# A change to a kernel

A Trainium2 kernel in Tile. Each change is traced through the code before it is run; then its result is given, and at the end why.

## The inputs

From the reference program:

~~~python
kernel_name = 'mk_gnn_resnorm_d1_gnn_r16_466f2a'
~~~

The reference program's inputs, by name, type and shape:

~~~text
x: float32 [3125, 128]
src: int32 [100000]
dst: int32 [100000]
edge_type_5: int32 [100000]
L0_gnn_W_Q: float32 [5, 8, 128, 16]
L0_gnn_W_K: float32 [5, 8, 128, 16]
L0_gnn_W_V: float32 [5, 8, 128, 16]
L0_gnn_attn_bias: float32 [5, 8]
L0_gnn_out_proj_w: float32 [128, 128]
L0_gnn_out_proj_b: float32 [128]
L0_gnn_ln_gamma: float32 [128]
L0_gnn_ln_beta: float32 [128]
~~~

## The kernel

This version passes the check below. Parts that the changes do not touch are left out, as marked.

~~~python
from contextlib import ExitStack
import concourse.bass as bass
import concourse.tile as tile
from concourse import mybir
from concourse._compat import with_exitstack
from concourse.masks import make_identity
F32 = mybir.dt.float32
BF16 = mybir.dt.bfloat16
I32 = mybir.dt.int32
AF = mybir.ActivationFunctionType
ALU = mybir.AluOpType
AX = mybir.AxisListType
PSUM = bass.MemoryType.PSUM
DRAM = bass.MemoryType.DRAM
P = 128
N = 3125
NT = 25
NP = NT * P
R = 5
HEADS = 8
HD = 16
H = 128
E = 100000
C = 782
EP = P * C
NROW = R * NP
QW = H + HEADS
KVW = 2 * H
SW = H + 2 * HEADS
J = 34
NG = C // J
LN_EPS = 1e-5
BIG = 1e30
NEG4 = -4e9
GE = 512
T = GE // P
NGR = -(-E // GE)
HG = 99
HR = NGR - HG
GP = NGR * GE
WN = 25
WR = WN * R
CATCH_UP = ()
RH = 3
D = 64
LW = HEADS + 1
PW = H + HEADS
FAR = 4000
AHEAD = 2
LAG = 8
LAG_H = 7
HALVED = 0
SR = 250
NSR = E // SR
SB = P * E // N // SR
SPAD = 5
QB = 3
KVB = 22
HELD = 21
KVA = 9
@with_exitstack
def gnn_kernel(
    ctx: ExitStack,
# ... lines 64 to 77 left out
):
    nc = tc.nc
    flag = ctx.enter_context(tc.tile_pool(name="flag", bufs=1))
    n_bad_i = flag.tile([1, 1], I32, name="n_bad_i")
# ... lines 82 to 91 left out
def slack(n):
    n = min(n, N)
    e = E * n / N
    return int(5.0 * max(e * (1 - e / E), 0.0) ** 0.5) + 16 if 0 < n < N else 0
def full_at(n, more=0):
    last = E // N * n + slack(n) + more
    return -(-min(E, last) // GE) - 1 if n < N else NGR - 1
def block_of(g, ends=tuple(P * (b + 1) for b in range(NT))):
    return min(
        b for b, n in enumerate(ends)
        if n >= N or E // N * n - slack(n) >= min(E, (g + 1) * GE)
    )
NF = NT - 1 - HALVED
MB = [(P * b, P * (b + 1), None) for b in range(NF)]
for b in range(NF, NT):
    MB += [(n, min(n + P // 2, N), b) for n in range(P * b, min(P * (b + 1), N), P // 2)]
MEND = tuple(n for _, n, _ in MB)
NM = len(MB)
def windowed_path(
    tc, n_bad_i, x, src, dst, edge_type, w_q, w_k, w_v, attn_bias, out_w, out_b, gamma, beta, out
):
    nc = tc.nc
    ctx = ExitStack()
    const = ctx.enter_context(tc.tile_pool(name="const", bufs=1))
    dram = ctx.enter_context(tc.tile_pool(name="dram", bufs=1, space=DRAM))
    kv_d = dram.tile([((NT - 1) * P + 64) * R, KVW], F32, name="kv_d")
    q_d = dram.tile([NP * R, 3 * H], BF16, name="q_d")
    m_d = dram.tile([NP * R, 3 * HEADS], BF16, name="m_d")
    lg_d = dram.tile([GP, LW], F32, name="lg_d")
    key_d = dram.tile([NGR, GE], BF16, name="key_d")
    def keep(name, shape, dt=F32):
        return const.tile(shape, dt, name=name)
# ... lines 124 to 141 left out
    def buffers(those):
        for i in those:
            kvs_[i] = ctx.enter_context(tc.tile_pool(name=f"kvp{i}", bufs=1)).tile(
                [P, T, KVW], F32, name=f"kv{i}"
            )
    at_once = range(KVA)
    buffers(at_once)
    ahead = ctx.enter_context(tc.tile_pool(name="ahead", bufs=3))
    pre = ExitStack()
    load = pre.enter_context(tc.tile_pool(name="load", bufs=1))
    pps = pre.enter_context(tc.tile_pool(name="pps", bufs=1, space=PSUM))
    work = pre.enter_context(tc.tile_pool(name="work", bufs=2))
    full = (NT - 1) * P
    xn = load.tile([P, NT, H], F32, name="xn")
    nc.vector.memset(xn[:, NT - 1, :], 0.0)
    nc.sync.dma_start(xn[:, :4, :], x[: 4 * P].rearrange("(i p) h -> p i h", p=P))
    fr = load.tile([1, NGR + NSR], I32, name="fr")
# ... lines 159 to 169 left out
    wn = load.tile([3 * R * HEADS, H * HD], F32, name="wn")
# ... lines 171 to 179 left out
    lr = load.tile([1, NGR], I32, name="lr")
# ... lines 181 to 186 left out
    base = load.tile([HG, 2], I32, name="base")
    ident = keep("ident", [P, P])
    make_identity(nc, ident)
    def iota(name, pattern, n, base=0, mult=0, dt=F32, pool=const):
        t = pool.tile([P, n], dt, name=name)
        nc.gpsimd.iota(
            t, pattern=pattern, base=base, channel_multiplier=mult,
            allow_small_or_imprecise_dtypes=True,
        )
        return t
    node = iota("node", [[P, NT]], NT, mult=1)
    row_of = iota("row_of", [[0, 1]], 1, mult=1)
    row_at = iota("row_at", [[1, P]], P)
    step = iota("step", [[1, P]], P, mult=-1, pool=load)
    slot = iota("slot", [[1, D]], D)
# ... lines 202 to 212 left out
    nextp = load.tile([P, P], F32, name="nextp")
    nc.vector.tensor_scalar(nextp, step, -1.0, None, op0=ALU.is_equal)
    wrap = load.tile([P, P], F32, name="wrap")
# ... lines 216 to 221 left out
    off = load.tile([1, NT], F32, name="off")
    cap = load.tile([P, NM], F32, name="cap")
# ... lines 224 to 227 left out
    off_h = load.tile([P, NT], F32, name="off_h")
    for b in range(NF, NT - 1):
        nc.gpsimd.memset(off_h[:, b : b + 1], float(slack(P * b + P // 2)))
    warm = load.tile([1, 1], F32, name="warm")
    nc.scalar.copy(warm, eps_t[0:1, :])
    for n in range(8):
        busy = pps.tile([P, 4, P], F32, name="busy", tag="pr", bufs=4)
# ... lines 235 to 239 left out
    for d0 in range(0, HD, 4):
        wp = pps.tile([P, 4, 3, R, HEADS], F32, name="wp", tag="wp", bufs=2)
        for d in range(4):
# ... lines 243 to 245 left out
            )
        copy = nc.vector.tensor_copy if d0 % 8 == 0 else nc.scalar.copy
        for s, to in enumerate((kv_to[:, 0], kv_to[:, 1], q_to)):
            copy(to[:, :, :, d0 : d0 + 4], wp[:, :, s].rearrange("h d r k -> h r k d"))
    def load_rows(name, a, pad):
        t = load.tile([HG, 2, GE], I32, name=name)
        nc.vector.memset(t[:, 1, :], pad)
        nc.scalar.dma_start(t[:, 0, :], a[: HG * GE].rearrange("(g i) -> g i", i=GE))
        nc.scalar.dma_start(
            t[: HR - 1, 1, :], a[HG * GE : (NGR - 1) * GE].rearrange("(g i) -> g i", i=GE)
        )
        rest = E - (NGR - 1) * GE
        nc.scalar.dma_start(
            t[HR - 1 : HR, 1, :rest], a[(NGR - 1) * GE :].rearrange("(g i) -> g i", g=1)
        )
        return t
    dst_r = load_rows("dst_r", dst, FAR)
    typ_r = load_rows("typ_r", edge_type, 0)
    src_r = load_rows("src_r", src, 0)
    firsts = load.tile([P, (NT + 2) * SB], F32, name="firsts")
    nc.vector.memset(firsts[:, :SPAD], -1.0)
    nc.vector.memset(firsts[:, SPAD + NSR :], float(FAR))
    frf = load.tile([1, NGR + NSR], F32, name="frf")
    def begins():
        nc.vector.tensor_copy(frf, fr)
        fp = pps.tile([P, NSR], F32, name="fp", tag="tr", bufs=2)
        nc.tensor.matmul(fp, ones[0:1, :], frf[:, NGR:], start=True, stop=True)
        nc.vector.tensor_copy(firsts[:, SPAD : SPAD + NSR], fp)
    nodes = load.tile([1, NGR - 1], F32, name="nodes")
    def windows_a():
        nc.vector.tensor_copy(first, frf[:, :NGR])
        nc.vector.tensor_scalar_mul(first5, frf[:, :NGR], float(R))
        nc.vector.tensor_tensor(
            nodes, frf[:, 1:NGR], frf[:, : NGR - 1], op=ALU.subtract
        )
    def windows_b():
        fp = pps.tile([P, NGR - 1], F32, name="fp", tag="tr", bufs=2)
        nc.tensor.matmul(fp, ones[0:1, :], nodes, start=True, stop=True)
        shift = load.tile([P, NGR - 1], F32, name="shift")
        nc.vector.tensor_scalar(shift, fp, float(R), row_of, op0=ALU.mult, op1=ALU.subtract)
        nc.vector.tensor_tensor(
            carried[:, 1:, :], shift[:, :, None].to_broadcast([P, NGR - 1, R]),
            less_r[:, None, :].to_broadcast([P, NGR - 1, R]), op=ALU.is_equal,
        )
    grp = load.tile([P, NT], F32, name="grp")
    grp_i = load.tile([P, NT], I32, name="grp_i")
    nodeh = load.tile([P, NT], F32, name="nodeh")
    nc.vector.tensor_scalar_add(nodeh, node, -0.5)
    into = load.tile([P, NT], F32, name="into")
    live = {}
    def window(g, table, engine):
        return nc.values_load(
            table[0:1, g : g + 1],
            engines=[engine],
            min_val=0,
            max_val=(N - 1) * (R if table is first5 else 1),
            skip_runtime_bounds_check_because="destinations are nodes",
        )
    SPE, ACTE = mybir.EngineType.SP, mybir.EngineType.Activation
    def fetch_keys(g):
        kt = ahead.tile([P, T, P], BF16, name="kt")
        nc.sync.dma_start(kt.rearrange("w t p -> w (t p)"), key_d[g].partition_broadcast(P))
        live["kt", g] = kt
    def fetch_q(g):
        qw = ahead.tile([P, 3, H], BF16, name="qw")
        f = window(g, first5, SPE)
        nc.sync.dma_start(qw.rearrange("w s h -> w (s h)"), q_d[bass.ds(f, P), :])
        live["qw", g] = qw
    kept = {}
    def turn(b):
        tp = pps.tile([P, P], F32, name="tp", tag="tr", bufs=2)
        nc.tensor.transpose(tp, xn[:, b, :], ident)
        if b < QB:
            kept[b] = xT = load.tile([P, P], F32, name=f"xT{b}")
        else:
            xT = work.tile([P, P], F32, name="xT", bufs=4)
        nc.vector.tensor_copy(xT, tp)
        return xT
    def table(b, xT):
        n_ = P if b < NT - 1 else 64
        kvs = work.tile([P, R * 2, H], F32, name="kvs", bufs=3)
        wf = wkv.rearrange("h r s c -> h (r s) c")
        for n, (c0, c1) in enumerate(((0, 4), (4, 8), (8, 10))):
            pr = pps.tile([P, 4, H], F32, name="pr", tag="pr", bufs=4)
# ... lines 330 to 332 left out
            if n != 1:
                nc.scalar.copy(kvs[:, c0:c1, :], pr[:, : c1 - c0, :])
            else:
                nc.vector.tensor_copy(kvs[:, c0:c1, :], pr[:, : c1 - c0, :])
        nc.sync.dma_start(
# ... lines 338 to 340 left out
    def rows_of():
        less = load.tile([P, NT, 3, SB], F32, name="less")
        rows = firsts.rearrange("p (b s) -> p b s", s=SB)
        for i in range(3):
            nc.vector.tensor_tensor(
                less[:, :, i, :], rows[:, i : i + NT, :],
                node[:, :, None].to_broadcast([P, NT, SB]), op=ALU.is_lt,
            )
        nc.vector.tensor_reduce(grp, less.rearrange("p b i s -> p b (i s)"), AX.X, ALU.add)
        nc.vector.tensor_tensor(grp, grp, row0, op=ALU.add)
        nc.vector.tensor_scalar(grp, grp, 0.0, None, op0=ALU.max)
        nc.vector.tensor_copy(grp_i, grp)
    def in_row(b):
        dr = work.tile([P, SR], I32, name="dr", bufs=8)
        nc.gpsimd.indirect_dma_start(
            out=dr, out_offset=None, in_=dst.rearrange("(g i) -> g i", i=SR),
            in_offset=bass.IndirectOffsetOnAxis(ap=grp_i[:, b : b + 1], axis=0),
        )
        return dr
    def count(b, dr):
        sign = work.tile([P, SR], F32, name="sign")
        nc.scalar.activation(
            sign, dr, AF.Sign, bias=nodeh[:, b : b + 1], scale=-1.0,
            accum_out=into[:, b : b + 1],
        )
    kvrow = load.tile([HG, 2, GE], F32, name="kvrow")
    keyr = load.tile([HG, 2, GE], F32, name="keyr")
    typr = load.tile([HG, 2, GE], F32, name="typr")
    def keys_a():
        nc.vector.tensor_copy(base, dst_r[:, :, 0])
        basef = load.tile([HG, 2], F32, name="basef")
        nc.vector.tensor_copy(basef, base)
        for s in range(2):
            nc.vector.tensor_scalar(
                keyr[:, s, :], dst_r[:, s, :], basef[:, s : s + 1], float(R),
                op0=ALU.subtract, op1=ALU.mult,
            )
    def keys_b():
        nc.vector.tensor_tensor(keyr, keyr, typ_r, op=ALU.add)
        keyb = load.tile([HG, 2, T, P], BF16, name="keyb")
        nc.vector.tensor_copy(keyb, keyr.rearrange("g s (p t) -> g s t p", t=T))
        nc.scalar.dma_start(key_d[:HG, :], keyb[:, 0].rearrange("g t p -> g (t p)"))
        for p0, p1 in ((0, HR - 1), (HR - 1, HR)):
            nc.scalar.dma_start(
                key_d[HG + p0 : HG + p1, :], keyb[p0:p1, 1].rearrange("g t p -> g (t p)")
            )
    def keys_c():
        nc.vector.scalar_tensor_tensor(
            kvrow.rearrange("g s i -> g (s i)"), src_r.rearrange("g s i -> g (s i)"), float(R),
            typ_r.rearrange("g s i -> g (s i)"), op0=ALU.mult, op1=ALU.add,
        )
        nc.scalar.activation(typr, typ_r, AF.Identity, bias=1.0)
    def along(a, s, put):
        ep = pps.tile([P, T, HG], F32, name="ep", tag="wp", bufs=2)
        for t in range(T):
            nc.tensor.transpose(ep[:, t, :], a[:, s, t::T], ident[:HG, :HG])
        n = HR if s else HG
        put(ep[:, :, :n], slice(s * HG, s * HG + n))
    def put_idx(ep, g):
        nc.vector.tensor_copy(idx[:, :, g], ep)
    def put_key(ep, g):
        nc.scalar.mul(nkey[:, :, g], ep, -1.0)
    def put_typ(ep, g):
        nc.scalar.copy(typ1[:, :, g], ep)
    def sorted_rows():
        srt = load.tile([HG, 2, GE], BF16, name="srt")
        nc.vector.tensor_tensor(
            srt[:, :, : GE - 1], dst_r[:, :, : GE - 1], dst_r[:, :, 1:], op=ALU.is_gt
        )
        nc.vector.tensor_reduce(vio[:HG, 0:1], srt[:, :, : GE - 1], AX.XY, ALU.add)
    def sorted_ends():
        lrf = load.tile([1, 2, NGR], F32, name="lrf")
        nc.vector.tensor_copy(lrf[:, 0, :], lr)
        nc.vector.tensor_tensor(lrf[:, 1, :], lrf[:, 0, :], frf[:, :NGR], op=ALU.subtract)
        nc.vector.tensor_scalar(
            lrf[:, 1, :], lrf[:, 1, :], float(WN - 1), None, op0=ALU.is_gt, op1=ALU.add,
            accum_out=vio[0:1, 1:2],
        )
        nc.vector.tensor_tensor(
            lrf[:, 1, : NGR - 1], lrf[:, 0, : NGR - 1], frf[:, 1:NGR], op=ALU.is_gt
        )
        nc.vector.tensor_reduce(vio[0:1, 2:3], lrf[:, 1, : NGR - 1], AX.X, ALU.add)
    begin = load.tile([P, NT + 1], F32, name="begin")
    degs = load.tile([P, NT], F32, name="degs")
    def starts():
        nc.vector.memset(begin[:, NT:], float(E))
        nc.vector.tensor_scalar(into, into, 0.5, SR / 2, op0=ALU.mult, op1=ALU.add)
        nc.vector.scalar_tensor_tensor(
            begin[:, :NT], grp, float(SR), into, op0=ALU.mult, op1=ALU.add
        )
        nc.vector.tensor_tensor(start_i[:, :NF], begin[:, :NF], cap[:, :NF], op=ALU.min)
        endp = pps.tile([P, NT], F32, name="endp", tag="tr", bufs=2)
        nc.tensor.matmul(endp, nextp, begin[:, :NT], start=True, stop=False)
        nc.tensor.matmul(endp, wrap, begin[:, 1:], start=False, stop=True)
        nc.vector.tensor_tensor(degs, endp, begin[:, :NT], op=ALU.subtract)
        nc.vector.tensor_copy(deg[:, :NF], degs[:, :NF])
    def halves():
        hp = pps.tile([P, 2, 2, NT - NF], F32, name="hp", tag="tr", bufs=2)
        for h in range(2):
            twice = load.tile([P, 2, P // 2], F32, name=f"twice{h}")
# ... lines 441 to 449 left out
        for i, to in enumerate((start_i, deg)):
            for h in range(2):
# ... lines 452 to 454 left out
                if i:
                    nc.vector.tensor_copy(to[:, NF + h :: 2], hp[:, i, h, :m])
                else:
                    nc.vector.tensor_tensor(
                        to[:, NF + h :: 2], hp[:, i, h, :m], cap[:, NF + h :: 2], op=ALU.min
                    )
    def checks():
        many = load.tile([P, NT], F32, name="many")
# ... lines 463 to 465 left out
        dev = load.tile([1, 2, NT], F32, name="dev")
        nc.vector.tensor_tensor(dev[:, 0, :], begin[0:1, :NT], mid[0:1, :], op=ALU.subtract)
        nc.vector.tensor_scalar_mul(dev[:, 1, :], dev[:, 0, :], -1.0)
        nc.vector.tensor_tensor(dev[:, 0, :], dev[:, 0, :], dev[:, 1, :], op=ALU.max)
        nc.vector.tensor_tensor(dev[:, 0, :], dev[:, 0, :], off, op=ALU.is_gt)
        if NF < NT - 1:
            half = slice(P // 2, P // 2 + 1)
            devh = load.tile([P, 2, NT - 1 - NF], F32, name="devh")
# ... lines 474 to 478 left out
            nc.vector.tensor_scalar_mul(dh[:, 1, :], dh[:, 0, :], -1.0)
            nc.vector.tensor_tensor(dh[:, 0, :], dh[:, 0, :], dh[:, 1, :], op=ALU.max)
            nc.vector.tensor_tensor(dh[:, 0, :], dh[:, 0, :], off_h[half, NF : NT - 1], op=ALU.is_gt)
            nc.vector.tensor_reduce(vio[half, 1:2], dh[:, 0, :], AX.X, ALU.add)
        dsum = load.tile([1, 1], F32, name="dsum")
        nc.vector.tensor_reduce(dsum, dev[:, 0, :], AX.X, ALU.add)
        nc.vector.tensor_tensor(vio[0:1, 2:3], vio[0:1, 2:3], dsum, op=ALU.add)
        vp = pps.tile([P, 4], F32, name="vp", tag="tr", bufs=2)
# ... lines 487 to 489 left out
    ow = load.tile([P, H], F32, name="ow")
    def small_loads():
        nc.scalar.dma_start(beta_t, beta.partition_broadcast(P))
        nc.scalar.dma_start(gamma_t, gamma.partition_broadcast(P))
        nc.scalar.dma_start(ow, out_w)
        nc.scalar.dma_start(bias4, attn_bias.partition_broadcast(P))
        nc.scalar.dma_start(lift, out_b.rearrange("(o h) -> o h", o=1))
    def small():
        nc.vector.tensor_scalar_mul(bias4, bias4, 4.0)
        for h in range(2):
            nc.vector.tensor_copy(
                bias_h[h * P // 2 : (h + 1) * P // 2],
                bias4[h * P // 2 : (h + 1) * P // 2, :, h * HEADS // 2 : (h + 1) * HEADS // 2],
            )
        nc.vector.tensor_tensor(lift, lift, beta_t[0:1, :], op=ALU.subtract)
        op_ = pps.tile([P, P], F32, name="op_", tag="tr", bufs=2)
        nc.tensor.transpose(op_, ow, ident)
        nc.scalar.copy(out_wT, op_)
    def first_queries(b):
        q3 = work.tile([P, R, 3, H], BF16, name="q3s", bufs=QB)
        parts = []
        for c0, c1 in ((0, 3), (3, R)):
            pr = pps.tile([P, 4, H], F32, name="pr", tag="pr", bufs=4)[:, : c1 - c0, :]
            nc.tensor.matmul(pr, kept[b], wq[:, c0:c1, :], start=True, stop=True)
            nc.scalar.copy(q3[:, c0:c1, 0, :], pr)
            rem = work.tile([P, 3, H], F32, name="rem", bufs=2)[:, : c1 - c0, :]
# ... lines 516 to 524 left out
    def no_maxima():
        nc.scalar.dma_start(
            m_d.rearrange("(p a) c -> p (a c)", p=P), oT.bitcast(BF16)[:, : NT * R * 3 * HEADS]
        )
# ... lines 529 to 575 left out
    ps = ctx.enter_context(tc.tile_pool(name="ps", bufs=2, space=PSUM))
    buffers(i for i in range(KVB) if i not in at_once)
    hold = ctx.enter_context(tc.tile_pool(name="hold", bufs=HELD))
    flow = ctx.enter_context(tc.tile_pool(name="flow", bufs=2))
    late_flow = ctx.enter_context(tc.tile_pool(name="late_flow", bufs=2))
    def gather(g):
        kv = kvs_[g % KVB]
        for t in range(T):
            nc.gpsimd.indirect_dma_start(
                out=kv[:, t, :], out_offset=None, in_=kv_d[:, :],
                in_offset=bass.IndirectOffsetOnAxis(ap=idx[:, t, g : g + 1], axis=0),
            )
    def fetch_x(name, b):
        n = min(P, N - b * P)
        xb = flow.tile([P, H], F32, name=name, bufs=2 if name == "xq" else 3)
        if n < P:
            nc.vector.memset(xb, 0.0)
        nc.sync.dma_start(xb[:n], x[b * P : b * P + n, :])
        live[name, b] = xb
    def turn_q(b):
        tp = ps.tile([P, P], F32, name="tp", tag="fin", bufs=1)
        nc.tensor.transpose(tp, live.pop(("xq", b)), ident)
        live["tp"] = tp
    def turned(b):
        live["xT", b] = xT = flow.tile([P, P], F32, name="xTq", bufs=1)
        nc.scalar.copy(xT, live.pop("tp"))
        live["q3", b] = flow.tile([P, R, 3, H], BF16, name="q3", bufs=1)
    def queries(b, c0, c1):
        pr = ps.tile([P, c1 - c0, H], F32, name="prq", tag="fin", bufs=1)
        nc.tensor.matmul(pr, live["xT", b], wq[:, c0:c1, :], start=True, stop=True)
        live["pr"] = pr, live["q3", b][:, c0:c1], c1 - c0
    def first_part():
        pr, q3, n = live["pr"]
        nc.scalar.copy(q3[:, :, 0, :], pr)
    def remainder():
        pr, q3, n = live.pop("pr")
        rem = flow.tile([P, 3, H], F32, name="rem", bufs=1)
        nc.vector.tensor_tensor(rem[:, :n], pr, q3[:, :, 0, :], op=ALU.subtract)
        live["rem"] = rem[:, :n], q3
    def second_part():
        rem, q3 = live["rem"]
        nc.scalar.copy(q3[:, :, 1, :], rem)
    def third_part():
        rem, q3 = live.pop("rem")
        nc.vector.tensor_tensor(q3[:, :, 2, :], rem, q3[:, :, 1, :], op=ALU.subtract)
    def store_q(b):
        live.pop(("xT", b))
        nc.sync.dma_start(
            q_d[b * P * R : (b + 1) * P * R, :].rearrange("(p r) c -> p (r c)", r=R),
            live.pop(("q3", b)).rearrange("p r s h -> p (r s h)"),
        )
    def spot(g):
        hot = hold.tile([WR, T, P], BF16, name="hot")
        nc.vector.tensor_scalar(hot, live.pop(("kt", g))[:WR], row_of[:WR], None, op0=ALU.is_equal)
        live["hot", g] = hot
    def spread_q(g):
        hot, qw = live["hot", g], live.pop(("qw", g))
        qe = ps.tile([P, T, H], F32, name="qe")
        for t in range(T):
            for s in range(3):
                nc.tensor.matmul(
                    qe[:, t, :], hot[:, t, :], qw[:WR, s, :], start=(s == 0), stop=(s == 2)
                )
        live["qe", g] = qe
    def types(g):
        lg = hold.tile([P, T, LW], F32, name="lg")
        nc.scalar.copy(lg[:, :, HEADS], typ1[:, :, g])
        live["lg", g] = lg
    def logits(g):
        kv, lg = kvs_[g % KVB], live["lg", g]
        prod = flow.tile([P, T, H], F32, name="prod", bufs=1)
        nc.vector.tensor_tensor(prod, kv[:, :, :H], live.pop(("qe", g)), op=ALU.mult)
        nc.vector.tensor_reduce(
            lg[:, :, :HEADS], prod.rearrange("p t (k d) -> p t k d", d=HD), AX.X, ALU.add
        )
    def store_logits(g):
        nc.sync.dma_start(
            lg_d[g * GE : (g + 1) * GE, :].rearrange("(p t) c -> p (t c)", t=T),
            live["lg", g].rearrange("p t c -> p (t c)"),
        )
    def maxima_load(b):
        ell = late_flow.tile([P, D, LW], F32, name="ell", bufs=1)
        nc.gpsimd.indirect_dma_start(
            out=ell.rearrange("p s c -> p (s c)"), out_offset=None,
            in_=lg_d[: (full_at(MEND[b], D) + 1) * GE, :],
            in_offset=bass.IndirectOffsetOnAxis(ap=start_i[:, b : b + 1], axis=0),
        )
        live["ell", b] = ell
    def maxima(b, c0, c1):
        whole = MB[b][2] is None
        nh = HEADS if whole else HEADS // 2
        if c0 == 0:
            ell = live.pop(("ell", b))
            by_head = ps.tile([P, HEADS, D], F32, name="by_head", bufs=1)[:, :nh]
            if whole:
                nc.scalar.copy(by_head, ell[:, :, :HEADS].rearrange("p s k -> p k s"))
            else:
                for h in range(2):
                    at = slice(h * P // 2, (h + 1) * P // 2)
# ... lines 675 to 677 left out
            mine = late_flow.tile([P, D], F32, name="mine", bufs=1)
# ... lines 679 to 681 left out
            mx = late_flow.tile([P, R, HEADS], F32, name="mx", bufs=1)
            mx = mx.rearrange("p r k -> p (r k)")[:, : R * nh].rearrange("p (r k) -> p r k", k=nh)
            live["max", b] = by_head, mine, mx
        by_head, mine, mx = live["max", b]
        n = c1 - c0
        shut = late_flow.tile([P, R, D], F32, name="shut", bufs=1)
# ... lines 688 to 691 left out
        wl = late_flow.tile([P, RH * HEADS, D], F32, name="wl", tag="wl", bufs=1)
# ... lines 693 to 698 left out
        )
        nc.vector.tensor_reduce(mx[:, c0:c1], wl, AX.X, ALU.max)
        if c1 < R:
            return
        live.pop(("max", b))
        bias = bias4 if whole else bias_h
        nc.vector.tensor_tensor(mx, mx, bias, op=ALU.add)
        nc.vector.scalar_tensor_tensor(mx, mx, NEG4, bias, op0=ALU.max, op1=ALU.subtract)
        m3 = late_flow.tile([P, R, 2, 3, HEADS // 2], BF16, name="m3")
        if whole:
            mxs = mx.rearrange("p r (h k) -> p r h k", h=2)
        else:
            m3, mxs = m3[:, :, :1], mx[:, :, None, :]
        nc.vector.tensor_copy(m3[:, :, :, 0, :], mxs)
# ... lines 713 to 716 left out
    def store_m(b):
        n0, n1, part = MB[b]
        m3 = live.pop(("m3", b))
        to = m_d[n0 * R : (n0 + (P if part is None else P // 2)) * R, :]
        if part is None:
            nc.sync.dma_start(
                to.rearrange("(p r) c -> p (r c)", r=R), m3.rearrange("p r h s k -> p (r h s k)")
            )
        else:
            to = to.rearrange("(p r) (h c) -> h p r c", r=R, h=2)
            for h in range(2):
# ... lines 728 to 731 left out
    def fetch_m(g):
        mw = late_flow.tile([P, 2, 3, HEADS // 2], BF16, name="mw", bufs=4)
        f = window(g, first5, SPE)
        nc.sync.dma_start(mw.rearrange("w h s k -> w (h s k)"), m_d[bass.ds(f, P), :])
        live["mw", g] = mw
    def spread_m(g, times):
        me = ps.tile([P, T, times, 2, HEADS // 2], F32, name="me", tag="me")
        hot, mw = live.pop(("hot", g)), live.pop(("mw", g))
        for t in range(T):
            for s in range(3):
                nc.tensor.matmul(
                    me[:, t], hot[:, t, :],
                    mw[:WR, None, :, s, :].to_broadcast([WR, times, 2, HEADS // 2]),
                    start=(s == 0), stop=(s == 2),
                )
        live["mde", g] = me[:, :, 0].rearrange("p t h k -> p t (h k)")
    def less_max(g):
        mde = live["mde", g]
        nc.vector.tensor_tensor(mde, live.pop(("lg", g))[:, :, :HEADS], mde, op=ALU.subtract)
    def exps(g):
        mde = live["mde", g]
        nc.scalar.activation(mde, mde, AF.Exp, scale=0.25)
    def weigh(g):
        wv, kv = late_flow.tile([P, T, PW], F32, name="wv"), kvs_[g % KVB]
        live["wv", g] = wv
        nc.vector.tensor_tensor(
            wv[:, :, :H].rearrange("p t (k d) -> p t k d", d=HD),
            kv[:, :, H:].rearrange("p t (k d) -> p t k d", d=HD),
            live["mde", g][:, :, :, None].to_broadcast([P, T, HEADS, HD]),
            op=ALU.mult,
        )
    def weights(g):
        nc.scalar.copy(live["wv", g][:, :, H:], live.pop(("mde", g)))
    def places(g, on_dve):
        at = late_flow.tile([P, T, WR], F32, name="at", bufs=3)
        for t in range(T):
            if t < on_dve:
# ... lines 769 to 771 left out
                )
            else:
                nc.scalar.activation(
                    at[:, t, :], row_at[:, :WR], AF.Abs, bias=nkey[:, t, g : g + 1], scale=1.0
# ... lines 776 to 778 left out
    def sums(g, done):
        both = ps.tile([P, PW + WN], F32, name="pp")
# ... lines 781 to 795 left out
    def carry(g):
        if g < NGR - 1:
            pt = late_flow.tile([WR, PW], F32, name="pt")
            nc.scalar.copy(pt, live["pp", g])
            live["pt", g] = pt
    def norm(g):
        pp = live.pop(("pp", g))
        den = late_flow.tile([WR, HEADS], F32, name="den", bufs=1)
        nc.vector.tensor_scalar_add(den, pp[:, H:], 1e-12)
        nc.vector.reciprocal(den, den)
        o5 = late_flow.tile([WR, H], F32, name="o5")
        nc.vector.tensor_tensor(
            o5.rearrange("p (k d) -> p k d", d=HD),
            pp[:, :H].rearrange("p (k d) -> p k d", d=HD),
            den[:, :, None].to_broadcast([WR, HEADS, HD]),
            op=ALU.mult,
        )
        live["o5", g] = o5
    def by_node(g):
        f = window(g, first, ACTE)
        nc.scalar.copy(oT[:, bass.ds(f, WN)], live.pop(("op", g)))
    def project(b):
        n = min(P, N - b * P)
        pj = ps.tile([P, H], F32, name="pj", tag="fin", bufs=1)
        nc.tensor.matmul(pj[:n], oT[:, b * P : b * P + n], out_wT, start=True, stop=False)
        nc.tensor.matmul(pj[:n], ones[0:1, :n], lift, start=False, stop=True)
        live["pj", b] = pj
    def pair():
        return late_flow.tile([P, 2, nc.vector.BN_AGGR_DIM], F32, name="mv", bufs=4)
    def moments(mv, h, n):
        stats = late_flow.tile([P, nc.vector.BN_STATS_DIM], F32, name="stats")
        nc.vector.bn_stats(stats[:n], h)
        nc.vector.bn_aggr(mv[:n], stats[:n])
    def residual(b):
        n = min(P, N - b * P)
        if ("mv", b) not in live:
            live["mv", b] = pair()
            nc.vector.memset(live["mv", b], 0.0)
        xb = live["xr", b]
        nc.vector.tensor_tensor(xb[:n], xb[:n], beta_t[:n], op=ALU.add)
        h = late_flow.tile([P, H], F32, name="h", bufs=3)
        nc.vector.tensor_tensor(h[:n], live.pop(("pj", b))[:n], xb[:n], op=ALU.add)
        moments(live["mv", b][:, 0, :], h[:n], n)
        live["h", b] = h
    def roots(b):
        sd = late_flow.tile([P, 2], F32, name="sd")
        nc.scalar.activation(sd, live["mv", b][:, :, 1], AF.Sqrt, bias=eps_t, scale=1.0)
        live["sd", b] = sd
    def norms(b):
        sd, mv = live.pop(("sd", b)), live.pop(("mv", b))
        nc.vector.reciprocal(sd, sd)
        if b < NT:
            n = min(P, N - b * P)
            h = live.pop(("h", b))
            nc.vector.scalar_tensor_tensor(
                h[:n], h[:n], mv[:n, 0, 0:1], gamma_t[:n], op0=ALU.subtract, op1=ALU.mult
            )
            y = late_flow.tile([P, H], F32, name="y")
            nc.vector.scalar_tensor_tensor(
                y[:n], h[:n], sd[:n, 0:1], live.pop(("xr", b))[:n], op0=ALU.mult, op1=ALU.add
            )
            if ("mv", b + 1) not in live:
                live["mv", b + 1] = pair()
                nc.vector.memset(live["mv", b + 1], 0.0)
            nxt = live["mv", b + 1]
            moments(nxt[:, 1, :], y[:n], n)
            live["y", b] = y
        if b:
            n = min(P, N - (b - 1) * P)
            z = late_flow.tile([P, H], F32, name="z")
            nc.vector.tensor_scalar(
                z[:n], live.pop(("y", b - 1))[:n], mv[:n, 1, 0:1], sd[:n, 1:2],
                op0=ALU.subtract, op1=ALU.mult,
            )
            live["z", b - 1] = z
    def store_z(b):
        n = min(P, N - b * P)
        nc.sync.dma_start(out[b * P : b * P + n, :], live.pop(("z", b))[:n, :])
    step_of, n = {}, 0
    for g in range(NGR):
        step_of[g] = n
        n += 2 if g in CATCH_UP else 1
    group_at = {k: g for g, k in step_of.items()}
    final = step_of[NGR - 1]
    def lag(b):
        return LAG if MB[b][2] is None else LAG_H
    full_step = [step_of[full_at(n, D)] for n in MEND]
    ready = [full_step[b] + lag(b) for b in range(NM)]
    at_k, k = {}, 0
    for v in range(NGR):
        k = max(k + 1, ready[block_of(v, MEND)])
        at_k[v] = k
    v_at = {k: v for v, k in at_k.items()}
    last_k = at_k[NGR - 1]
    done_at = {b: at_k[full_at(P * (b + 1))] + 4 for b in range(NT)}
    for b in range(1, NT):
        done_at[b] = max(done_at[b], done_at[b - 1] + 1)
    root_at = {b: d + 2 for b, d in done_at.items()}
    for b in range(NT):
        if final - 1 <= root_at[b] <= last_k:
            root_at[b] = max(last_k, root_at[b - 1]) + 1
    root_at[NT] = root_at[NT - 1] + 2
    norm_at = {b: r + (r < final - 1) for b, r in root_at.items()}
    q_from = []
    for b in range(NT):
        f = step_of[min(g for g in range(NGR) if min(block_of(g) + 1, NT - 1) >= b)] - 10
        while any(f <= d <= f + 2 for d in done_at.values()):
            f -= 1
        q_from.append(f)
# ... lines 905 to 908 left out
    for k in range(-2, root_at[NT] + 2):
# ... lines 910 to 914 left out
        if -2 in q_step:
            fetch_x("xq", q_step[-2])
        for b in range(NT):
            if done_at[b] - 1 == k:
                fetch_x("xr", b)
            if norm_at[b + 1] + 1 == k:
# ... lines 921 to 926 left out
        for u in range(NGR):
            if max(at_k[u] - 3, ready[block_of(u, MEND)] - 2) == k:
                fetch_m(u)
        while gathered < NGR - 1 and step_of[gathered + 1] <= k + (AHEAD if k < final - 16 else 1):
            gathered += 1
            gather(gathered)
        for b in range(NM):
            if full_step[b] + 1 == k:
                maxima_load(b)
        for b in range(NT):
            if done_at[b] + 1 == k:
                residual(b)
        if v_at.get(k - 4) is not None:
            by_node(v_at[k - 4])
        if v_at.get(k - 2) is not None:
            carry(v_at[k - 2])
        if 1 in q_step:
# ... lines 944 to 948 left out
        if v_at.get(k + 1) is not None:
            spread_m(v_at[k + 1], 8 if k + 1 in group_at else 12)
        if v_at.get(k - 1) is not None or v_at.get(k - 3) is not None:
            sums(v_at.get(k - 1), v_at.get(k - 3))
# ... lines 953 to 960 left out
            weights(v)
        if k + 1 in group_at:
            types(group_at[k + 1])
        if v_at.get(k - 2) is not None:
            norm(v_at[k - 2])
        if g is not None:
            logits(g)
            store_logits(g)
        if k + 2 in group_at:
            spot(group_at[k + 2])
        if v_at.get(k + 1) is not None:
            places(v_at[k + 1], 2 if k >= final - 1 else 0)
        if 3 in q_step or 4 in q_step:
            third_part()
        if 2 in q_step or 3 in q_step:
            remainder()
        for b in range(NM):
# ... lines 978 to 982 left out
            if ready[b] - 4 == k:
                maxima(b, 4 if whole else 0, R)
        for b in range(NT):
            if done_at[b] == k:
                project(b)
        for b in range(NT + 1):
            if root_at[b] == k:
                roots(b)
            if norm_at[b] == k:
# ... lines 992 to 1016 left out
):
    nc = tc.nc
    const = ctx.enter_context(tc.tile_pool(name="const", bufs=1))
    dram = ctx.enter_context(tc.tile_pool(name="dram", bufs=1, space=DRAM))
    ps = ctx.enter_context(tc.tile_pool(name="ps", bufs=1, space=PSUM))
    q_tab = dram.tile([NROW + 1, QW], F32, name="q_tab")
    kv_tab = dram.tile([NROW + 1, KVW], F32, name="kv_tab")
    presorted = dram.tile([EP, 2], I32, name="presorted")
    by_pair = dram.tile([EP, 2], I32, name="by_pair")
    states = dram.tile([EP + 1, SW], F32, name="states")
    edges = ctx.enter_context(tc.tile_pool(name="edges", bufs=1))
    pay = edges.tile([P, C, 2], I32, name="pay")
    pos = edges.tile([P, C], F32, name="pos")
    pos_i = edges.tile([P, C], I32, name="pos_i")
    ones_c = edges.tile([P, C], F32, name="ones_c")
    nc.vector.memset(ones_c, 1.0)
    load_ctx = ExitStack()
    load = load_ctx.enter_context(tc.tile_pool(name="load", bufs=1))
    def load_edges(name, a, pad):
        t = load.tile([P, C], I32, name=name)
        nc.vector.memset(t, pad)
        for p0, p1 in ((0, 112), (112, 127)):
            rows = a[p0 * C : p1 * C]
            nc.sync.dma_start(t[p0:p1, :], rows.rearrange("(p c) -> p c", c=C))
        rest = E - 127 * C
        nc.sync.dma_start(t[127:128, :rest], a[127 * C : E].rearrange("(p c) -> p c", p=1))
        return t
    dst_t = load_edges("dst_t", dst, 0)
    typ_t = load_edges("typ_t", edge_type, R)
    src_t = load_edges("src_t", src, 0)
    x_t = const.tile([P, NT, H], F32, name="x_t")
# ... lines 1048 to 1051 left out
    ident = const.tile([P, P], F32, name="ident")
    make_identity(nc, ident)
    step_i = const.tile([P, P], I32, name="step_i")
    nc.gpsimd.iota(step_i, pattern=[[1, P]], base=0, channel_multiplier=-1)
    lane = const.tile([P, P], BF16, name="lane")
# ... lines 1057 to 1059 left out
    row0 = const.tile([P, 1], F32, name="row0")
# ... lines 1061 to 1067 left out
    before = const.tile([P, P], F32, name="before")
    nc.vector.tensor_scalar(before, step_i, 0.0, None, op0=ALU.is_gt)
    upto = const.tile([P, P], F32, name="upto")
    nc.vector.tensor_scalar(upto, step_i, 0.0, None, op0=ALU.is_ge)
    ones = const.tile([P, P], F32, name="ones")
    nc.vector.memset(ones, 1.0)
    zeros = const.tile([1, KVW], F32, name="zeros")
# ... lines 1075 to 1084 left out
    def scatter(table, group):
        for j in range(C):
            st = nc.gpsimd.indirect_dma_start(
                out=table[:, :],
                out_offset=bass.IndirectOffsetOnAxis(ap=pos_i[:, j : j + 1], axis=0),
                in_=pay[:, j, :],
                in_offset=None,
            )
            tc.declare_no_dep(st.ins, group=group, reason="every edge has a row of its own")
            tc.add_to_no_dep_group(group, st.ins)
    digit = load.tile([P, C], I32, name="digit")
    here = load.tile([P, C], F32, name="here")
    run = load.tile([P, C], F32, name="run")
    off = load.tile([P, 1], F32, name="off")
    so_far = load.tile([P, 1], F32, name="so_far")
    value = load.tile([P, 1], F32, name="value")
    def rank_by_digit(n_values):
# ... lines 1102 to 1104 left out
        with tc.For_i(0, n_values, 1):
            nc.vector.tensor_scalar(here, digit, value, None, op0=ALU.is_equal)
            nc.vector.tensor_tensor_scan(run, ones_c, here, 0.0, op0=ALU.mult, op1=ALU.add)
            both = ps.tile([P, 2], F32, name="small", tag="small", bufs=2)
# ... lines 1109 to 1124 left out
    gamma_t = const.tile([P, H], F32, name="gamma_t")
    nc.sync.dma_start(gamma_t, gamma.partition_broadcast(P))
    beta_t = const.tile([P, H], F32, name="beta_t")
    nc.sync.dma_start(beta_t, beta.partition_broadcast(P))
    out_b_t = const.tile([P, H], F32, name="out_b_t")
    nc.sync.dma_start(out_b_t, out_b.partition_broadcast(P))
    eps_t = const.tile([P, 1], F32, name="eps_t")
    nc.vector.memset(eps_t, LN_EPS)
    def transposed(in_, name):
        t = ps.tile([P, P], F32, name=name, tag="tr", bufs=2)
        nc.tensor.transpose(t, in_, ident)
        return t
    out_wT = const.tile([P, H], F32, name="out_wT")
    with tc.tile_pool(name="proj", bufs=2) as proj:
        w = proj.tile([P, 3 * R, H], F32, name="w", bufs=1)
# ... lines 1140 to 1145 left out
        bias4 = proj.tile([P, R, HEADS], F32, name="bias4", bufs=1)
        nc.scalar.dma_start(bias4, attn_bias.partition_broadcast(P))
        nc.vector.tensor_scalar_mul(bias4, bias4, 4.0)
        ow = proj.tile([P, H], F32, name="ow", bufs=1)
# ... lines 1150 to 1153 left out
        for i in range(NT):
            xT = proj.tile([P, P], F32, name="xT")
            nc.vector.tensor_copy(xT, transposed(x_t[:, i, :], "xT_ps"))
            qs = proj.tile([P, R, QW], F32, name="qs")
            kvs = proj.tile([P, R, 2, H], F32, name="kvs")
            kvf = kvs.rearrange("p r s h -> p (r s) h")
            for n, (b0, b1) in enumerate(((0, 4), (4, 7), (7, 11), (11, 15))):
                pr = ps.tile([P, 4, H], F32, name="pr", bufs=3)
# ... lines 1162 to 1167 left out
                elif n == 2:
                    nc.scalar.copy(kvf[:, 2:6, :], pr)
                else:
                    nc.vector.tensor_copy(kvf[:, 6:10, :], pr)
            nc.vector.tensor_copy(qs[:, :, H:], bias4)
            nc.sync.dma_start(q_rows[i * P : (i + 1) * P], qs)
            nc.sync.dma_start(kv_rows[i * P : (i + 1) * P], kvs.rearrange("p r s h -> p r (s h)"))
    last_i = const.tile([P, P], I32, name="last_i")
    with tc.tile_pool(name="hist", bufs=2) as hist:
        digit_i = hist.tile([P, 2, C], I32, name="digit_i", bufs=1)
        nc.vector.tensor_scalar(digit_i[:, 0, :], pay[:, :, 1], P - 1, None, op0=ALU.bitwise_and)
        nc.vector.tensor_scalar(digit_i[:, 1, :], pay[:, :, 1], 7, None, op0=ALU.arith_shift_right)
        digits = hist.tile([P, 2, C], BF16, name="digits", bufs=1)
        nc.vector.tensor_copy(digits, digit_i)
        table = ps.tile([P, P], F32, name="table", tag="acc")
        for g in range(NG):
            hot = hist.tile([P, 2, J, P], BF16, name="hot")
# ... lines 1185 to 1199 left out
        n_edges = hist.tile([P, P], F32, name="n_edges", bufs=1)
        nc.vector.tensor_copy(n_edges, table)
        ends = ps.tile([P, 2, P], F32, name="ends", tag="acc")
        nc.tensor.matmul(ends[:, 0, :], upto, n_edges, start=True, stop=True)
        nc.tensor.matmul(ends[:, 1, :], ones, n_edges, start=True, stop=True)
        first = hist.tile([P, P + 1], F32, name="first", bufs=1)
# ... lines 1206 to 1210 left out
        last = hist.tile([P, P], F32, name="last", bufs=1)
# ... lines 1212 to 1214 left out
    idx = edges.tile([P, C, 2], I32, name="idx")
    nc.sync.dma_start(idx, by_pair.rearrange("(p c) w -> p c w", c=C))
    reset = edges.tile([P, C], F32, name="reset")
# ... lines 1218 to 1220 left out
    trail = const.tile([P, SW], F32, name="trail")
    state_rows = states[:EP].rearrange("(p c) w -> p c w", c=C)
    with tc.tile_pool(name="flow", bufs=2) as flow:
        old = None
        for g in range(NG):
            j0 = g * J
            q = flow.tile([P, J, QW], F32, name="q")
            kv = flow.tile([P, J, KVW], F32, name="kv")
# ... lines 1229 to 1238 left out
            st = flow.tile([P, J, SW], F32, name="st")
# ... lines 1240 to 1243 left out
            lg = flow.tile([P, J, HEADS], F32, name="lg")
# ... lines 1245 to 1248 left out
            for k in range(HEADS):
                nc.vector.tensor_tensor_scan(
                    m[:, :, k],
                    rs,
                    lg[:, :, k],
                    0.0 if old is None else old[:, J - 1, H + HEADS + k : H + HEADS + k + 1],
                    op0=ALU.add,
                    op1=ALU.max,
                )
            nc.vector.tensor_scalar_max(m, m, NEG4)
            ex = flow.tile([P, 2, J, HEADS], F32, name="ex")
            nc.vector.tensor_tensor(ex[:, 1], lg, m, op=ALU.subtract)
            if old is None:
                nc.vector.memset(ex[:, 0, 0, :], 0.0)
            else:
                nc.vector.tensor_tensor(
                    ex[:, 0, 0, :], old[:, J - 1, H + HEADS :], m[:, 0, :], op=ALU.subtract
# ... lines 1266 to 1283 left out
            for c in range(H + HEADS):
                k = c // HD if c < H else c - H
                nc.vector.tensor_tensor_scan(
                    st[:, :, c],
                    ex[:, 0, :, k],
                    st[:, :, c],
                    0.0 if old is None else old[:, J - 1, c : c + 1],
                    op0=ALU.mult,
                    op1=ALU.add,
# ... lines 1293 to 1296 left out
    with tc.tile_pool(name="carry", bufs=1) as carry:
        key0 = carry.tile([P, 1], F32, name="key0")
        nc.vector.tensor_copy(key0, idx[:, 0, 1:2])
        key1 = carry.tile([P, 1], F32, name="key1")
        nc.vector.tensor_copy(key1, idx[:, C - 1, 1:2])
        same = carry.tile([P, P], F32, name="same")
# ... lines 1303 to 1310 left out
        shut = carry.tile([P, P], F32, name="shut")
# ... lines 1312 to 1315 left out
        wide = carry.tile([P, HEADS, P], F32, name="wide")
# ... lines 1317 to 1319 left out
        cm = carry.tile([P, HEADS], F32, name="cm")
        nc.vector.tensor_reduce(cm, wide, AX.X, ALU.max)
        part = carry.tile([P, HEADS, P], F32, name="part")
        for k in range(HEADS):
            row = transposed(cm[:, k : k + 1].to_broadcast([P, P]), "cm_row")
            nc.vector.tensor_scalar(
                part[:, k, :], row, tm[:, k : k + 1], 0.0, op0=ALU.subtract, op1=ALU.max
            )
        nc.scalar.activation(part, part, AF.Exp, scale=-0.25)
# ... lines 1329 to 1331 left out
        came = ps.tile([P, H + HEADS], F32, name="came", tag="acc")
# ... lines 1333 to 1337 left out
        lead = carry.tile([P, C], F32, name="lead")
        nc.vector.tensor_scalar(lead, idx[:, :, 1], key0, None, op0=ALU.is_equal)
        end = carry.tile([P, 1], F32, name="end")
        nc.vector.tensor_reduce(end, lead, AX.X, ALU.add)
        end_i = carry.tile([P, 1], I32, name="end_i")
        nc.vector.tensor_tensor(end_i, end, row0, op=ALU.add)
        got = carry.tile([P, SW], F32, name="got")
# ... lines 1345 to 1350 left out
        new = carry.tile([P, SW], F32, name="new")
        nm = new[:, H + HEADS :]
        nc.vector.tensor_tensor(nm, got[:, H + HEADS :], cm, op=ALU.max)
        f = carry.tile([P, 2, HEADS], F32, name="f")
        nc.vector.tensor_tensor(f[:, 0, :], got[:, H + HEADS :], nm, op=ALU.subtract)
        nc.vector.tensor_tensor(f[:, 1, :], cm, nm, op=ALU.subtract)
        nc.scalar.activation(f, f, AF.Exp, scale=0.25)
        add = carry.tile([P, H + HEADS], F32, name="add")
# ... lines 1359 to 1375 left out
    with tc.tile_pool(name="node", bufs=3) as node:
        def normed(y, h):
            stats = node.tile([P, nc.vector.BN_STATS_DIM], F32, name="stats")
            nc.vector.bn_stats(stats, h)
            mv = node.tile([P, nc.vector.BN_AGGR_DIM], F32, name="mv")
            nc.vector.bn_aggr(mv, stats)
            sd = node.tile([P, 1], F32, name="sd")
            nc.scalar.activation(sd, mv[:, 1:2], AF.Sqrt, bias=eps_t, scale=1.0)
            nc.vector.reciprocal(sd, sd)
            nc.vector.tensor_scalar(y, h, mv[:, 0:1], sd, op0=ALU.subtract, op1=ALU.mult)
        for i in range(NT):
            sg = node.tile([P, R, SW], F32, name="sg")
# ... lines 1388 to 1395 left out
            den = node.tile([P, R, HEADS], F32, name="den")
            nc.vector.tensor_scalar_add(den, sg[:, :, H : H + HEADS], 1e-12)
            nc.vector.reciprocal(den, den)
            o5 = node.tile([P, R, HEADS, HD], F32, name="o5")
# ... lines 1400 to 1406 left out
            o = node.tile([P, H], F32, name="o")
            nc.vector.tensor_reduce(o, o5.rearrange("p r k d -> p (k d) r"), AX.X, ALU.add)
            oT = node.tile([P, P], F32, name="oT")
            nc.scalar.copy(oT, transposed(o, "o_ps"))
            pj = ps.tile([P, H], F32, name="pj", tag="pr", bufs=3)
            nc.tensor.matmul(pj, oT, out_wT, start=True, stop=True)
            h = node.tile([P, H], F32, name="h")
            nc.vector.tensor_tensor(h, pj, out_b_t, op=ALU.add)
            nc.vector.tensor_tensor(h, h, x_t[:, i, :], op=ALU.add)
            y = node.tile([P, H], F32, name="y")
# ... lines 1417 to 1420 left out
            z = node.tile([P, H], F32, name="z")
# ... lines 1422 to 1424 left out
_INS = [
# ... lines 1426 to 1438 left out
def kernel(**inputs):
# ... lines 1440 to 1444 left out
    for name in _INS:
        a = np.ascontiguousarray(inputs[name])
        arrays[f"in_{name}"] = a
        args.append(
            nc.dram_tensor(f"in_{name}", a.shape, mybir.dt.from_np(a.dtype), kind="ExternalInput").ap()
        )
    args.append(nc.dram_tensor("out_0", (N, H), F32, kind="ExternalOutput").ap())
    with tile.TileContext(nc) as tc:
        gnn_kernel(tc, *args)
    r = run_bass_kernel_spmd(nc, [arrays], core_ids=[0])
    return r.results[0]["out_0"]
~~~

## The check

Each version is built for the chip and then run in the instruction-level simulator with its race detector on. The run must end, and the outputs must be finite and agree with the reference within bounds. A version can fail by a data race, a semaphore race, a deadlock, NaN or inf, wrong values, a read of memory that it has not written, or a refusal by the build. The simulator fills memory that was never written with NaN and refuses most reads of bytes that still belong to an earlier tile. Tile gives a tile its slot at its first write; tiles of one tag take their slots in the order in which the code first writes them, while other ready work may be reordered; a deadlock over slots is found when the kernel is built. The race detector takes semaphore waits and drains, with what follows from them, as order. Queue order serves between TensorE's matmuls and transposes, except in the row-tile case below; on another engine it does not order a compute instruction's write after an earlier compute instruction's read, whatever the distance. It also counts as data races, when nothing orders them, two engines on one PSUM bank and 32-partition quadrant, reads included; two matmuls from different row tiles of one tiling mode into one bank and quadrant; and two Pool instructions in which different Q7 cores both read or both write the same 16 partitions, the cores being counted from each operand's start partition. A wait on an engine's compute instruction covers its earlier compute instructions. Most reads of SBUF or PSUM bytes last written under another tensor's name are refused, padding included.

## Change 1, to the kernel above

~~~diff
--- before.py
+++ after.py
@@ -46,7 +46,7 @@
 LW = HEADS + 1
 PW = H + HEADS
 FAR = 4000
-AHEAD = 2
+AHEAD = 3
 LAG = 8
 LAG_H = 7
 HALVED = 0
@@ -55,7 +55,7 @@
 SB = P * E // N // SR
 SPAD = 5
 QB = 3
-KVB = 22
+KVB = 23
 HELD = 21
 KVA = 9
 @with_exitstack
@@ -587,7 +587,7 @@
             )
     def fetch_x(name, b):
         n = min(P, N - b * P)
-        xb = flow.tile([P, H], F32, name=name, bufs=2 if name == "xq" else 3)
+        xb = flow.tile([P, H], F32, name=name, bufs=2 if name == "xq" else 5)
         if n < P:
             nc.vector.memset(xb, 0.0)
         nc.sync.dma_start(xb[:n], x[b * P : b * P + n, :])
@@ -892,8 +892,8 @@
         done_at[b] = max(done_at[b], done_at[b - 1] + 1)
     root_at = {b: d + 2 for b, d in done_at.items()}
     for b in range(NT):
-        if final - 1 <= root_at[b] <= last_k:
-            root_at[b] = max(last_k, root_at[b - 1]) + 1
+        if root_at[b] >= final - 1:
+            root_at[b] = max(root_at[b], last_k + 2, root_at[b - 1] + 1)
     root_at[NT] = root_at[NT - 1] + 2
     norm_at = {b: r + (r < final - 1) for b, r in root_at.items()}
     q_from = []
@@ -933,9 +933,6 @@
         for b in range(NM):
             if full_step[b] + 1 == k:
                 maxima_load(b)
-        for b in range(NT):
-            if done_at[b] + 1 == k:
-                residual(b)
         if v_at.get(k - 4) is not None:
             by_node(v_at[k - 4])
         if v_at.get(k - 2) is not None:
@@ -963,6 +960,9 @@
             types(group_at[k + 1])
         if v_at.get(k - 2) is not None:
             norm(v_at[k - 2])
+        for b in range(NT):
+            if done_at[b] + 1 == k:
+                residual(b)
         if g is not None:
             logits(g)
             store_logits(g)
~~~

### Trace

1. Hunks.
- `AHEAD` 2→3: `gather` is issued one step earlier; touches `kvs_[g % KVB]`.
- `KVB` 22→23: one more `[P, T, KVW]` F32 buffer.
- `fetch_x`: tag `xr` goes from 3 to 5 slots.
- `root_at`: every late root moves to at least `last_k + 2`; this touches tags `mv` (4), `h` (3), `xr` (5), `sd`, `y` (2), `z` (2).
- `residual(b)` moves later inside its step; touches `pj` (PSUM tag `fin`, 1 slot), `h`, `mv`.

2. Schedule numbers. NGR = 196, final = 195, HALVED = 0, so NM = 25 and the lag is 8, except for b=24, where it is `LAG_H` = 7. `full_at(n, more)` = ceil((32n + slack + more)/512) − 1.
- b=0: slack(128) = int(5·62.7)+16 = 329; (4096+329+64)/512 → full_step 8, ready 16.
- b=10, n=1408: slack 802; 45922/512 → 89, ready 97.
- b=22, n=2944: slack 385; 94657 → 184, ready 192.
- b=23, n=3072: slack 220; 98588 → 192, ready 200.
- b=24: 195, ready 202.

3. `at_k`. `block_of(v)` needs 32n − slack ≥ (v+1)·512.
- Block 0 covers v ≤ 6: at_k[0]=16, a distance of 16.
- Block 10: block 9 (slack 793, 40167) covers up to v=77, so at_k[78] ≥ 97, a distance of 19.
- n=1536: slack 806, 50022 → 97, ready 105; first v is 86 (44254/512 = 86.4), distance 19.
- n=1664: slack 804, 54116 → 105, ready 113; first v 94 (48346/512), distance 19.
- `k+1` per group carries the distance forward: at_k[v] = v+19. In the tail ready 200 meets v=183 (202) and ready 202 meets v=191 (210), so neither binds.

4. Is a kv buffer overwritten in program order before its last read? `gather(g)` is issued at k = g−3 and writes the buffer of group g−23, which `weigh` reads at about (g−23)+19 = g−4. Before the change: k = g−2 against g−22+19 = g−3. The one-step margin stays, so the reader precedes the new write in code and Tile adds the wait. The `kvs_` tiles are fixed, with no slot rotation. At the start `idx` is written in the pre-phase. From k ≥ 179 the look-ahead is 1, as before.

5. Space: +4·256·4 = 4096 B and +2·512 = 1024 B per partition. The lines of `const` are left out, so the total cannot be formed. Printed part: kv 23·4 KiB = 92 KiB; hold 21·(1024+144→160) ≈ 24.3 KiB; ahead ≈ 5.3 KiB; flow ≈ 12 KiB; late_flow roughly 25 KiB; `oT` about 12.5 KiB. The added buffer is opened after the pre-phase pools, since `KVA` is unchanged. About 170 KiB is counted against ≈208 KiB; an overflow is not shown.

6. `done_at` = at_k[full_at(128(b+1))]+4.
- b=21: n=2816, slack 488, 90600 → 176; done 199.
- b=22: 94593 → 184; done 207.
- b=23: 98524 → 192; done 215.
- b=24: 195; done 218.
- b=20: n=2688, slack 564, 86580 → 169; done 192, root 194 = final−1, so it is late as well.

Old roots: b20 215, b21 216, b22 217, b23 217, b24 220, root[25] 222. New roots: 216, 217, 218, 219, 220, root[25] 222. `norm_at` equals the root for these.

7. Tag `h`, `bufs=3`. `residual` runs at done+1: b20 193, b21 200, b22 208, b23 216, b24 219. h[b] is last read in `norms(b)`. Old code: norms(20) at 215 frees h20 before residual(23) at 216 needs the fourth tile. New code: at k=216 `residual(23)` is written before the `roots`/`norms` loop at the end of the step, with h20, h21, h22 alive. The write of h23 needs h20's slot, freed by norms(20) later in code.

8. Is that a cycle? Tile may reorder other ready work, so data dependence decides. norms(20) needs sd20 (roots(20), mv20), xr20, a `y` slot and mv21, all written earlier. `y`: y19 is alive, one slot is free. `sd`: free. `z`19 needs a slot that `store_z(17)` freed. `mv`: mv20 comes from norms(19); residual(21), (22), (23) create mv21–23, four live tiles in four slots. mv23's memset needs mv19's slot, freed long before. `stats` (2 slots) is the catch: `moments` in residual(23) allocates a `stats` tile, and norms(20)'s `moments(nxt[:, 1, :], y[:n], n)` allocates the next of the same tag. Same-tag first writes follow code order, so `bn_stats` of norms(20) waits for `bn_stats(stats, h23)`, which waits for h23. But h20's last reader is the `y` instruction, `scalar_tensor_tensor(y[:n], h[:n], ...)`, before that `moments`. It needs no `stats`. h20 is released, h23 written, and the chain proceeds.

9. k=219: residual(24) finds h22 freed at 218, only h23 alive. mv24 needs mv20's slot, freed at 216. `xr`: fetches at 191, 198, 206, 214, 217; at 217 xr21–24 are alive, within 5.

10. Tag `fin`: `project(23)` at 215, read by residual(23) at 216. `q_from` keeps f..f+2 off `done_at`; the q-step calls using `fin` are partly left out. A `fin` tile written before `residual` in the same step waits for `pj`'s release; residual does not depend on it, and queries end well before 216.

11. Weighing. kv reuse keeps its margin, and space shows no overflow. The riskiest access is the write of h23 at k=216 with all three `h` slots held; the `y` line in norms(20) frees one and depends on nothing from residual(23). A build-time deadlock there comes next in likelihood, then space. The forecast is a pass.

Verdict before the run: it passes the check (chance of passing: 62 in 100).

### Result

The version deadlocked.

~~~text
DeadlockException: Deadlock detected!
Tile h_20012 (needed by I-20013, InstTensorTensor from kernel.py::837) is waiting for a slot of tag 'h' (without tag= or offset=, a tile's tag is its name) of pool 'late_flow' (bufs=3); all of that tag's slots are held by h_18888, h_19329, h_19718.
If the tiles on a line above must be live at the same time, raise bufs= for their tag or give some of them another tag.
  line 1452, in kernel: with tile.TileContext(nc) as tc:
~~~

## Trying a fix

Step 7 found the shortage: four tiles of tag `h` against `bufs=3`. The held h_18888, h_19329 and h_19718 fit h20, h21 and h22; h_20012, wanted by I-20013 at line 837, fits h23 of residual(23) at k=216. norms(20), the last reader of h20, stands later in that step. Step 8's escape was not realised.

~~~diff
--- before.py
+++ after.py
@@ -834,5 +834,5 @@
         xb = live["xr", b]
         nc.vector.tensor_tensor(xb[:n], xb[:n], beta_t[:n], op=ALU.add)
-        h = late_flow.tile([P, H], F32, name="h", bufs=3)
+        h = late_flow.tile([P, H], F32, name="h", bufs=4)
         nc.vector.tensor_tensor(h[:n], live.pop(("pj", b))[:n], xb[:n], op=ALU.add)
         moments(live["mv", b][:, 0, :], h[:n], n)
~~~

With four slots h23 needs no release from norms(20), and the later norms at 217 and 218 free h21 and h22 before residual(24) at 219. Tag `mv` just fits at four tiles, and `xr` at four of five. The new slot costs 512 bytes per partition; the trace counts about 170 KiB of 208. A tag or a space limit in left-out lines, or a race hidden by the deadlock, remains the risk. Chance of passing: 82 in 100.

The patched version passed the check.

The pass confirms that the fourth `h` slot was enough, with `mv` left at four; the patched version was not run on a chip. The patch cures the fault and adds no order. It gives up 512 bytes per partition and keeps every hunk of the change. The run does not show why the build left `norms(20)` behind the waiting write, and it tests no hunk of the change alone.

## Why change 1 failed

The message's own advice gives the rule: tiles of one tag that must be live together need that many slots in `bufs`.

In the kernel before the change, the root of block 20 was moved to `last_k` + 1 = 215, so `norms(20)` stood a step before `residual(23)`. The new `last_k + 2` in `root_at` puts it at 216, behind that write. Either position of `residual` precedes `norms` in a step, so its move is likely not the cause.

A count in code order alone does not decide every tag. The kernel before the change fetched `xr` for block 23 at 214 with blocks 20 to 22 holding all three slots, and it built. That write is a DMA from `nc.sync`, while the `h` write and the line that frees `h` are both on VectorE. The printed lines show no data dependence that forbids moving `norms(20)` ahead, so that link stays open.

On a chip. The build stops while the instructions are being ordered, so no program exists and nothing reaches a chip.

The trace in hindsight. Step 7 found the place: "The write of h23 needs h20's slot, freed by norms(20) later in code." Step 8 then dismissed it: "Tile may reorder other ready work, so data dependence decides." That turned "may reorder" into a guarantee that a release written later, on the same VectorE as the waiting write, would be moved ahead. No printed line secures that, so the step closed on assumed behaviour of the builder.

The diff raised `xr` from 3 to 5 for the same longer lifetime but left `h` alone. Step 11 named this write as the riskiest access and still ranked a pass first.

One number in step 6 is off: slack(2816) is 487, not 488, giving 90599; group 176 and `done_at` 199 stand. The space doubt in step 5 did not arise in the patched version.

To carry over. When a schedule change delays a tile's last reader, count the live tiles of every tag that reader frees, in code order, against `bufs`. If a write needs a slot whose release stands later in the code, do not rely on reordering; where both are on one engine inside `tc.manual_schedule()`, as here, forecast a slot deadlock. That the shared engine decides is inferred from `h` and `xr` alone, and no run tests it.
